# Reordering and re-lagging the ScalarE and TensorE stages of turn_pass

A Trainium2 kernel in raw Bass, reviewed for correctness before it was run.

## The reference

~~~python
import numpy as np
import jax
import jax.numpy as jnp
def _softmax(x, axis=-1):
    return jax.nn.softmax(x, axis=axis)
def _gelu(x):
    return jax.nn.gelu(x, approximate=True)
def _silu(x):
    return jax.nn.silu(x)
def _sigmoid(x):
    return jax.nn.sigmoid(x)
def _layernorm(x, axis=-1, eps=1e-05):
    m = jnp.mean(x, axis=axis, keepdims=True)
    v = jnp.var(x, axis=axis, keepdims=True)
    return (x - m) / jnp.sqrt(v + eps)
def _scatter_add(tgt, idx, src, axis=0):
    return tgt.at[idx].add(src)
def _segment_sum(src, seg, n):
    return jax.ops.segment_sum(src, seg, n)
kernel_name = 'mk_prb_d2_jaxref_r8_3534d8'
def setup_inputs(seed: int=0):
    np.random.seed(seed)
    _w = jnp.asarray
    def _L0_attn_setup():
        import jax, jax.numpy as jnp
        import numpy as np
        B, L, D1, D2, N = (4, 256, 128, 128, 512)
        key = jax.random.key(seed)
        k1, k2, k3 = jax.random.split(key, 3)
        inputs = jax.random.normal(k1, (B, L, D1), dtype=jnp.float32)
        key_param_tokens = jax.random.normal(k2, (N, D1), dtype=jnp.float32) * 0.02
        value_param_tokens = jax.random.normal(k3, (N, D2), dtype=jnp.float32) * 0.02
        return {'inputs': inputs, 'key_param_tokens': key_param_tokens, 'value_param_tokens': value_param_tokens}
    _L0_attn_in = _L0_attn_setup()
    def _L0_ffn_setup():
        import jax, jax.numpy as jnp
        import numpy as np
        H = 128
        I = 128
        E = 16
        K = 4
        LIMIT = 7.0
        ALPHA = 1.702
        EPS = 1e-05
        key = jax.random.key(seed)
        ks = jax.random.split(key, 8)
        x = jax.random.normal(ks[0], (2, 64, H), dtype=jnp.float32)
        norm_scale = jnp.ones((H,), dtype=jnp.float32)
        wg = jax.random.normal(ks[1], (H, E), dtype=jnp.float32) * 0.02
        bg = jax.random.normal(ks[2], (E,), dtype=jnp.float32) * 0.02
        w1 = jax.random.normal(ks[3], (E, H, 2 * I), dtype=jnp.float32) * 0.02
        b1 = jax.random.normal(ks[4], (E, 2 * I), dtype=jnp.float32) * 0.02
        w2 = jax.random.normal(ks[5], (E, I, H), dtype=jnp.float32) * 0.02
        b2 = jax.random.normal(ks[6], (E, H), dtype=jnp.float32) * 0.02
        return {'x': x, 'norm_scale': norm_scale, 'wg': wg, 'bg': bg, 'w1': w1, 'b1': b1, 'w2': w2, 'b2': b2}
    _L0_ffn_in = _L0_ffn_setup()
    def _L1_attn_setup():
        import jax, jax.numpy as jnp
        import numpy as np
        from jax.scipy.linalg import solve_triangular
        HID = 128
        H = 4
        D = HID // H
        P = H * D
        KW = 4
        C = 64
        EPS = 1e-05
        def _dwconv_silu(x, w):
            y = jax.lax.conv_general_dilated(x.transpose(0, 2, 1), w, window_strides=(1,), padding=[(KW - 1, 0)], feature_group_count=P, dimension_numbers=('NCH', 'OIH', 'NCH'))
            return jax.nn.silu(y).transpose(0, 2, 1)
        def _forward(x, Wq, Wk, Wv, Wb, conv_q_w, conv_k_w, conv_v_w, rms_w, Wo):
            B, L, _ = x.shape
            nc = L // C
            dt = x.dtype
            q = _dwconv_silu(x @ Wq, conv_q_w).reshape(B, L, H, D)
            k = _dwconv_silu(x @ Wk, conv_k_w).reshape(B, L, H, D)
            v = _dwconv_silu(x @ Wv, conv_v_w).reshape(B, L, H, D)
            q = q / jnp.linalg.norm(q, axis=-1, keepdims=True)
            k = k / jnp.linalg.norm(k, axis=-1, keepdims=True)
            beta = jax.nn.sigmoid(x @ Wb)
            def to_chunks(t):
                return t.transpose(0, 2, 1, 3).reshape(B, H, nc, C, D).transpose(2, 0, 1, 3, 4)
            Qc = to_chunks(q) * D ** (-0.5)
            Kc = to_chunks(k)
            Vc = to_chunks(v)
            Bc = beta.transpose(0, 2, 1).reshape(B, H, nc, C, 1).transpose(2, 0, 1, 3, 4)
            I32 = jnp.eye(C, dtype=jnp.float32)
            M = jnp.tril(jnp.ones((C, C), dt))
            def step(S, ch):
                Q, K, V, bt = ch
                Kb = K * bt
                Vb = V * bt
                A = jnp.eye(C, dtype=dt) + jnp.tril(jnp.einsum('bhcd,bhed->bhce', Kb, K), -1)
                T = solve_triangular(A.astype(jnp.float32), jnp.broadcast_to(I32, A.shape), lower=True).astype(dt)
                W = T @ Kb
                U = T @ Vb
                St = S.swapaxes(-1, -2)
                mid = U - W @ St
                O = Q @ St + jnp.einsum('bhcd,bhed->bhce', Q, K) * M @ mid
                S_new = S + mid.swapaxes(-1, -2) @ K
                return (S_new, O)
            S0 = jnp.zeros((B, H, D, D), dt)
            S, Os = jax.lax.scan(step, S0, (Qc, Kc, Vc, Bc))
            o = Os.transpose(1, 0, 3, 2, 4).reshape(B, L, H, D)
            o = o * jax.lax.rsqrt(jnp.mean(o * o, axis=-1, keepdims=True) + EPS) * rms_w
            o = o.reshape(B, L, P) @ Wo
            return (o, S)
        def _reference_tuple_inner(x, Wq, Wk, Wv, Wb, conv_q_w, conv_k_w, conv_v_w, rms_w, Wo):
            return _forward(x, Wq, Wk, Wv, Wb, conv_q_w, conv_k_w, conv_v_w, rms_w, Wo)
        key = jax.random.key(seed)
        ks = jax.random.split(key, 10)
        B, L = (4, 512)
        f32 = jnp.float32
        return {'x': jax.random.normal(ks[0], (B, L, HID), f32), 'Wq': jax.random.normal(ks[1], (HID, P), f32) * 0.02, 'Wk': jax.random.normal(ks[2], (HID, P), f32) * 0.02, 'Wv': jax.random.normal(ks[3], (HID, P), f32) * 0.02, 'Wb': jax.random.normal(ks[4], (HID, H), f32) * 0.02, 'conv_q_w': jax.random.normal(ks[5], (P, 1, KW), f32) * 0.2, 'conv_k_w': jax.random.normal(ks[6], (P, 1, KW), f32) * 0.2, 'conv_v_w': jax.random.normal(ks[7], (P, 1, KW), f32) * 0.2, 'rms_w': jnp.ones((D,), f32), 'Wo': jax.random.normal(ks[8], (P, HID), f32) * 0.02}
    _L1_attn_in = _L1_attn_setup()
    def _L1_ffn_setup():
        import jax, jax.numpy as jnp
        import numpy as np
        BLOCK = 16
        _GRID = jnp.array([0.0, 0.5, 1.0, 1.5, 2.0, 3.0, 4.0, 6.0], dtype=jnp.float32)
        _MID = jnp.array([0.25, 0.75, 1.25, 1.75, 2.5, 3.5, 5.0], dtype=jnp.float32)
        def fp4_quant_dequant(x):
            shape = x.shape
            xb = x.reshape(shape[:-1] + (shape[-1] // BLOCK, BLOCK))
            scale = jnp.max(jnp.abs(xb), axis=-1, keepdims=True) / 6.0
            scale = jnp.maximum(scale, jnp.float32(1e-12))
            xn = xb / scale
            idx = jnp.searchsorted(_MID, jnp.abs(xn))
            q = _GRID[idx] * jnp.sign(xn) * scale
            return q.reshape(shape)
        def fp4_linear(x, w):
            xq = fp4_quant_dequant(x)
            wq = fp4_quant_dequant(w)
            return jnp.einsum('bsk,nk->bsn', xq, wq)
        key = jax.random.key(seed)
        k1, k2, k3, k4 = jax.random.split(key, 4)
        H, I = (128, 352)
        x = jax.random.normal(k1, (4, 512, H), dtype=jnp.float32)
        w_gate = jax.random.normal(k2, (I, H), dtype=jnp.float32) * 0.02
        w_up = jax.random.normal(k3, (I, H), dtype=jnp.float32) * 0.02
        w_down = jax.random.normal(k4, (H, I), dtype=jnp.float32) * 0.02
        return {'x': x, 'w_gate': w_gate, 'w_up': w_up, 'w_down': w_down}
    _L1_ffn_in = _L1_ffn_setup()
    _d = {'L0_attn_inputs': _L0_attn_in['inputs'], 'L0_attn_key_param_tokens': _L0_attn_in['key_param_tokens'], 'L0_attn_value_param_tokens': _L0_attn_in['value_param_tokens'], 'L0_ffn_norm_scale': _L0_ffn_in['norm_scale'], 'L0_ffn_wg': _L0_ffn_in['wg'], 'L0_ffn_bg': _L0_ffn_in['bg'], 'L0_ffn_w1': _L0_ffn_in['w1'], 'L0_ffn_b1': _L0_ffn_in['b1'], 'L0_ffn_w2': _L0_ffn_in['w2'], 'L0_ffn_b2': _L0_ffn_in['b2'], 'L1_attn_Wq': _L1_attn_in['Wq'], 'L1_attn_Wk': _L1_attn_in['Wk'], 'L1_attn_Wv': _L1_attn_in['Wv'], 'L1_attn_Wb': _L1_attn_in['Wb'], 'L1_attn_conv_q_w': _L1_attn_in['conv_q_w'], 'L1_attn_conv_k_w': _L1_attn_in['conv_k_w'], 'L1_attn_conv_v_w': _L1_attn_in['conv_v_w'], 'L1_attn_rms_w': _L1_attn_in['rms_w'], 'L1_attn_Wo': _L1_attn_in['Wo'], 'L1_ffn_w_gate': _L1_ffn_in['w_gate'], 'L1_ffn_w_up': _L1_ffn_in['w_up'], 'L1_ffn_w_down': _L1_ffn_in['w_down']}
    _x0 = _d['L0_attn_inputs']
    _d['L0_attn_inputs'] = jax.random.normal(jax.random.fold_in(jax.random.key(seed), 1), (8, 1024, 128), dtype=_x0.dtype)
    del _x0
    return _d
def reference(L0_attn_inputs, L0_attn_key_param_tokens, L0_attn_value_param_tokens, L0_ffn_norm_scale, L0_ffn_wg, L0_ffn_bg, L0_ffn_w1, L0_ffn_b1, L0_ffn_w2, L0_ffn_b2, L1_attn_Wq, L1_attn_Wk, L1_attn_Wv, L1_attn_Wb, L1_attn_conv_q_w, L1_attn_conv_k_w, L1_attn_conv_v_w, L1_attn_rms_w, L1_attn_Wo, L1_ffn_w_gate, L1_ffn_w_up, L1_ffn_w_down):
    def _L0_attn_ref(inputs, key_param_tokens, value_param_tokens):
        import jax, jax.numpy as jnp
        import numpy as np
        B, L, D1, D2, N = (4, 256, 128, 128, 512)
        attn_weight = jnp.einsum('bld,nd->bln', inputs, key_param_tokens)
        n = attn_weight.shape[-1]
        l2 = jnp.sqrt(jnp.sum(attn_weight * attn_weight, axis=-1, keepdims=True))
        normed = attn_weight / l2 * jnp.sqrt(jnp.asarray(n, attn_weight.dtype))
        attn_weight = jax.nn.gelu(normed, approximate=False)
        return jnp.einsum('bln,nd->bld', attn_weight, value_param_tokens)
    def _L0_ffn_ref(x, norm_scale, wg, bg, w1, b1, w2, b2):
        import jax, jax.numpy as jnp
        import numpy as np
        H = 128
        I = 128
        E = 16
        K = 4
        LIMIT = 7.0
        ALPHA = 1.702
        EPS = 1e-05
        shape = x.shape
        xf = x.reshape(-1, shape[-1])
        xn = xf * jax.lax.rsqrt(jnp.mean(xf * xf, axis=-1, keepdims=True) + EPS) * norm_scale
        logits = xn @ wg + bg
        vals, idx = jax.lax.top_k(logits, K)
        gates = jax.nn.softmax(vals, axis=-1)
        gate_full = jnp.einsum('tke,tk->te', jax.nn.one_hot(idx, E, dtype=gates.dtype), gates)
        h = jnp.einsum('th,ehd->etd', xn, w1) + b1[:, None, :]
        a = jnp.minimum(h[..., ::2], LIMIT)
        b = jnp.clip(h[..., 1::2], -LIMIT, LIMIT)
        s = a * jax.nn.sigmoid(ALPHA * a) * (b + 1.0)
        y = jnp.einsum('eti,eih->eth', s, w2) + b2[:, None, :]
        t = jnp.einsum('eth,te->th', y, gate_full)
        return x + t.reshape(shape)
    def _L1_attn_ref(x, Wq, Wk, Wv, Wb, conv_q_w, conv_k_w, conv_v_w, rms_w, Wo):
        import jax, jax.numpy as jnp
        import numpy as np
        from jax.scipy.linalg import solve_triangular
        HID = 128
        H = 4
        D = HID // H
        P = H * D
        KW = 4
        C = 64
        EPS = 1e-05
        def _dwconv_silu(x, w):
            y = jax.lax.conv_general_dilated(x.transpose(0, 2, 1), w, window_strides=(1,), padding=[(KW - 1, 0)], feature_group_count=P, dimension_numbers=('NCH', 'OIH', 'NCH'))
            return jax.nn.silu(y).transpose(0, 2, 1)
        def _forward(x, Wq, Wk, Wv, Wb, conv_q_w, conv_k_w, conv_v_w, rms_w, Wo):
            B, L, _ = x.shape
            nc = L // C
            dt = x.dtype
            q = _dwconv_silu(x @ Wq, conv_q_w).reshape(B, L, H, D)
            k = _dwconv_silu(x @ Wk, conv_k_w).reshape(B, L, H, D)
            v = _dwconv_silu(x @ Wv, conv_v_w).reshape(B, L, H, D)
            q = q / jnp.linalg.norm(q, axis=-1, keepdims=True)
            k = k / jnp.linalg.norm(k, axis=-1, keepdims=True)
            beta = jax.nn.sigmoid(x @ Wb)
            def to_chunks(t):
                return t.transpose(0, 2, 1, 3).reshape(B, H, nc, C, D).transpose(2, 0, 1, 3, 4)
            Qc = to_chunks(q) * D ** (-0.5)
            Kc = to_chunks(k)
            Vc = to_chunks(v)
            Bc = beta.transpose(0, 2, 1).reshape(B, H, nc, C, 1).transpose(2, 0, 1, 3, 4)
            I32 = jnp.eye(C, dtype=jnp.float32)
            M = jnp.tril(jnp.ones((C, C), dt))
            def step(S, ch):
                Q, K, V, bt = ch
                Kb = K * bt
                Vb = V * bt
                A = jnp.eye(C, dtype=dt) + jnp.tril(jnp.einsum('bhcd,bhed->bhce', Kb, K), -1)
                T = solve_triangular(A.astype(jnp.float32), jnp.broadcast_to(I32, A.shape), lower=True).astype(dt)
                W = T @ Kb
                U = T @ Vb
                St = S.swapaxes(-1, -2)
                mid = U - W @ St
                O = Q @ St + jnp.einsum('bhcd,bhed->bhce', Q, K) * M @ mid
                S_new = S + mid.swapaxes(-1, -2) @ K
                return (S_new, O)
            S0 = jnp.zeros((B, H, D, D), dt)
            S, Os = jax.lax.scan(step, S0, (Qc, Kc, Vc, Bc))
            o = Os.transpose(1, 0, 3, 2, 4).reshape(B, L, H, D)
            o = o * jax.lax.rsqrt(jnp.mean(o * o, axis=-1, keepdims=True) + EPS) * rms_w
            o = o.reshape(B, L, P) @ Wo
            return (o, S)
        def _reference_tuple_inner(x, Wq, Wk, Wv, Wb, conv_q_w, conv_k_w, conv_v_w, rms_w, Wo):
            return _forward(x, Wq, Wk, Wv, Wb, conv_q_w, conv_k_w, conv_v_w, rms_w, Wo)
        return _reference_tuple_inner(x, Wq, Wk, Wv, Wb, conv_q_w, conv_k_w, conv_v_w, rms_w, Wo)[0]
    def _L1_ffn_ref(x, w_gate, w_up, w_down):
        import jax, jax.numpy as jnp
        import numpy as np
        BLOCK = 16
        _GRID = jnp.array([0.0, 0.5, 1.0, 1.5, 2.0, 3.0, 4.0, 6.0], dtype=jnp.float32)
        _MID = jnp.array([0.25, 0.75, 1.25, 1.75, 2.5, 3.5, 5.0], dtype=jnp.float32)
        def fp4_quant_dequant(x):
            shape = x.shape
            xb = x.reshape(shape[:-1] + (shape[-1] // BLOCK, BLOCK))
            scale = jnp.max(jnp.abs(xb), axis=-1, keepdims=True) / 6.0
            scale = jnp.maximum(scale, jnp.float32(1e-12))
            xn = xb / scale
            idx = jnp.searchsorted(_MID, jnp.abs(xn))
            q = _GRID[idx] * jnp.sign(xn) * scale
            return q.reshape(shape)
        def fp4_linear(x, w):
            xq = fp4_quant_dequant(x)
            wq = fp4_quant_dequant(w)
            return jnp.einsum('bsk,nk->bsn', xq, wq)
        gate = fp4_linear(x, w_gate)
        y = fp4_linear(x, w_up)
        h = jax.nn.silu(gate) * y
        return fp4_linear(h, w_down)
    x = L0_attn_inputs
    xn = _layernorm(x, axis=-1)
    x = x + _L0_attn_ref(xn, L0_attn_key_param_tokens, L0_attn_value_param_tokens) + _L0_ffn_ref(xn, L0_ffn_norm_scale, L0_ffn_wg, L0_ffn_bg, L0_ffn_w1, L0_ffn_b1, L0_ffn_w2, L0_ffn_b2)
    xn = _layernorm(x, axis=-1)
    x = x + _L1_attn_ref(xn, L1_attn_Wq, L1_attn_Wk, L1_attn_Wv, L1_attn_Wb, L1_attn_conv_q_w, L1_attn_conv_k_w, L1_attn_conv_v_w, L1_attn_rms_w, L1_attn_Wo) + _L1_ffn_ref(xn, L1_ffn_w_gate, L1_ffn_w_up, L1_ffn_w_down)
    return x
_drawn_inputs = setup_inputs
def setup_inputs(seed=0):
    import zlib
    import numpy as np
    out = dict(_drawn_inputs(seed))
    spreads = {'L0_ffn_norm_scale': (1.0, 0.6), 'L1_attn_rms_w': (1.0, 0.6)}
    factors = {'L0_ffn_wg': 7.468,
     'L0_ffn_bg': 8.0,
     'L0_ffn_w1': 8.0,
     'L0_ffn_b1': 8.0,
     'L0_ffn_w2': 7.92,
     'L0_ffn_b2': 8.0,
     'L1_attn_Wb': 20.336,
     'L1_ffn_w_gate': 8.0,
     'L1_ffn_w_up': 8.0,
     'L1_ffn_w_down': 8.0}
    for name, (base, spread) in spreads.items():
        noise = np.random.default_rng([zlib.crc32(name.encode()), seed]).standard_normal(out[name].shape)
        drawn = base * np.exp(spread * noise) if base else spread * noise
        out[name] = jnp.asarray(drawn.astype(out[name].dtype))
    for name, factor in factors.items():
        out[name] = (out[name] * factor).astype(out[name].dtype)
    return out
~~~

## The kernel before

This version passed the check below.

Parts that the change does not touch are left out, as marked.

~~~python
import math
from contextlib import ExitStack
import numpy as np
import concourse.bass as bass
from concourse import mybir
F32 = mybir.dt.float32
F32R = mybir.dt.float32r
BF16 = mybir.dt.bfloat16
I32 = mybir.dt.int32
ALU = mybir.AluOpType
ACT = mybir.ActivationFunctionType
AX = mybir.AxisListType.X
P = 128
BATCH, SEQ, DIM = 8, 1024, 128
TOKENS = BATCH * SEQ
TILE = 512
SUBS = TILE // P
TILES = TOKENS // TILE
NSUB = TOKENS // P
PARAMS = 512
PC = PARAMS // P
EXPERTS, TOPK = 16, 4
LIMIT, ALPHA = 7.0, 1.702
GLU_LIMIT = LIMIT / (1.0 + math.exp(-ALPHA * LIMIT))
EPS = 1e-5
HEADS, HD = 4, 32
TAPS = 4
CH = 32
FFN = 352
FP4 = 16
FCH = [(0, 128), (128, 128), (256, 96)]
GROUP = 128
GROUPS = SEQ // GROUP
NCH = BATCH * GROUP // CH
EXPONENT = 0x7F800000
# ... lines 36 to 55 left out
def wait_before_product(pe, passed, sem, value):
    pe.wait_ge(sem, value)
    pe.sem_inc(passed, 1)
def sweep(eng, tiles, stages, straight_steps=0):
    most = max(lag for lag, _ in stages)
    first = max(most + 2 + (most % 2), straight_steps)
# ... lines 62 to 102 left out
def two_blocks_kernel(nc, x, key, value, norm_scale, wg, bg, w1, b1, w2, b2,
                      Wq, Wk, Wv, Wb, conv_q, conv_k, conv_v, rms_w, Wo, w_gate, w_up, w_down, out):
    with ExitStack() as ctx:
        def keep(name, shape, dt=F32):
            return ctx.enter_context(nc.sbuf_tensor(name, shape, dt))
        def scratch(name, shape, dt=F32):
            return nc.dram_tensor(name, shape, dt, kind="Internal").ap()
# ... lines 110 to 143 left out
        with ExitStack() as front:
            def hold(name, shape, dt=F32):
                return front.enter_context(nc.sbuf_tensor(name, shape, dt))
# ... lines 147 to 150 left out
            with nc.sbuf_tensor("xsT", [P, TOKENS], F32) as xsT, \
                    nc.sbuf_tensor("logits", [P, NSUB, EXPERTS], F32) as logits, \
                    nc.sbuf_tensor("top", [P, NSUB, 8], F32) as top:
# ... lines 154 to 160 left out
def setup_pass(nc, w, x, key, value, norm_scale, wg, bg, w1, b1, w2, b2,
               Wq, Wk, Wv, Wb, conv_q, conv_k, conv_v, rms_w, Wo, w_gate, w_up, w_down):
    with ExitStack() as ctx:
        def sb(name, shape, dt=F32):
            return ctx.enter_context(nc.sbuf_tensor(name, shape, dt))
        def sem(name):
            w["setup_sems"].append(ctx.enter_context(nc.semaphore(name)))
# ... lines 168 to 188 left out
        ps = [ctx.enter_context(nc.psum_tensor(f"setup_ps{i}", [P, 512], F32)) for i in range(7)]
# ... lines 190 to 277 left out
                chain.step(dve.reciprocal(var[:, :], diff[:, :]))
                chain.step(dve.tensor_tensor(w["rr"][:, :], var[:, :], w["rs"][:, :], ALU.mult))
                chain = Chain(dve, chain_sem, 0)
                dve.wait_ge(act_loaded, act_loads)
                chain.step(dve.tensor_scalar(w["wo"][:, :], wo_raw[:, :], rms_col[:, 0:1], None, ALU.mult))
                flat = "p c d -> p (c d)"
                fp4(dve, chain, gu_raw[:, :, :].rearrange(flat), gu_q[:, :, :].rearrange(flat),
                    gu_inv[:, :], gu_scale[:, :], gu_tmp[:, :, :].rearrange(flat), 48).then_inc(gu_ready, 1)
                fp4(dve, chain, down_raw[:, :], down_q[:, :], down_inv[:, :], down_scale[:, :],
                    down_tmp[:, :], FFN // FP4).then_inc(down_ready, 1)
                dve.wait_ge(loaded, sp_loads)
                dve.wait_ge(filled, 3 + 2 * HEADS)
                w1_split = w1_raw[:, :, :].rearrange("p e (i s) -> p e s i", s=2)
                dve.tensor_copy(w["ident16"][:, :], w["ident"][:, :]).then_inc(chain_sem, 1)
                chain.n += 1
                for s in range(2):
                    dve.tensor_scalar(w["w1"][:, :, s, :], w1_split[:, :, s, :], scale_col[:, 0:1], None,
                                      ALU.mult).then_inc(chain_sem, 1)
                    chain.n += 1
                dve.tensor_scalar(w["gram_wg"][:, DIM:], wg_raw[:, :], scale_col[:, 0:1], None,
                                  ALU.mult).then_inc(chain_sem, 1)
                chain.n += 1
                for i in range(2):
                    dve.wait_ge(turned, 1 + i)
                    dve.tensor_copy(w["wgu"][:, i, :], ps[3 + i][:, 0:FFN]).then_inc(taken, 1)
                dve.wait_ge(turned, 3)
                for c, (at, n) in enumerate(FCH):
                    dve.tensor_copy(w["wd"][0:n, c, :], ps[5][0:n, P * c:P * c + P]).then_inc(taken, 1)
                dve.wait_ge(turned, 4)
                dve.tensor_copy(w["keyT"][:, :], ps[0][:, :]).then_inc(taken, 1)
                dve.wait_ge(turned, 5)
                dve.tensor_copy(w["gram_wg"][:, 0:DIM], ps[1][:, 0:DIM]).then_inc(taken, 1)
                dve.wait_ge(turned, 6)
                dve.tensor_copy(w["b1"][:, 0, :], ps[2][:, 0:EXPERTS]).then_inc(taken, 1)
                dve.tensor_scalar(w["b1"][:, 1, :], ps[2][:, EXPERTS:2 * EXPERTS], 1.0, None,
                                  ALU.add).then_inc(taken, 1)
                dve.wait_ge(taken, 9)
            @block.tensor
            def _(pe):
                pe.wait_ge(filled, 3 + 2 * HEADS)
                ident = w["ident"]
                pe.wait_ge(gu_ready, 1)
                for i in range(2):
                    for c, (at, n) in enumerate(FCH):
                        mm = pe.transpose(ps[3 + i][:, at:at + n], gu_q[0:n, 3 * i + c, :], ident[0:n, 0:n])
                    mm.then_inc(turned, 1)
                pe.wait_ge(down_ready, 1)
                for c, (at, n) in enumerate(FCH):
                    mm = pe.transpose(ps[5][0:n, P * c:P * c + P], down_q[:, at:at + n], ident[:, :])
                mm.then_inc(turned, 1)
                pe.wait_ge(loaded, sp_loads)
                for c in range(PC):
                    mm = pe.transpose(ps[0][:, P * c:P * c + P], key_rows[:, c, :], ident[:, :])
                mm.then_inc(turned, 1)
                for c in range(PC):
                    mm = pe.matmul(ps[1][:, 0:DIM], key_rows[:, c, :], key_rows[:, c, :], start=(c == 0),
                                   stop=(c == PC - 1))
                mm.then_inc(turned, 1)
                b1_split = b1_raw[:, :].rearrange("e (i s) -> e s i", s=2)
                for s in range(2):
                    mm = pe.transpose(ps[2][:, EXPERTS * s:EXPERTS * s + EXPERTS], b1_split[:, s, :],
                                      ident[0:EXPERTS, 0:EXPERTS])
                mm.then_inc(turned, 1)
def nc_block(nc):
    def run(build):
        with nc.Block() as block:
            build(block)
    return run
def variance(dve, chain, st, mean, var, diff, tmp):
    me, m2e, mo, m2o = (st[:, :, k] for k in (1, 2, 4, 5))
    chain.step(dve.tensor_tensor(mean[:, :], me, mo, ALU.add))
    chain.step(dve.tensor_scalar(mean[:, :], mean[:, :], 0.5, None, ALU.mult))
    chain.step(dve.tensor_tensor(diff[:, :], me, mo, ALU.subtract))
    chain.step(dve.scalar_tensor_tensor(out=diff[:, :], in0=diff[:, :], scalar=0.25, in1=diff[:, :], op0=ALU.mult,
                                        op1=ALU.mult))
    chain.step(dve.tensor_tensor(tmp[:, :], m2e, m2o, ALU.add))
    chain.step(dve.scalar_tensor_tensor(out=var[:, :], in0=tmp[:, :], scalar=1.0 / DIM, in1=diff[:, :],
                                        op0=ALU.mult, op1=ALU.add))
def turn_pass(nc, w, f):
    with ExitStack() as ctx:
        def sb(name, shape, dt=F32):
            return ctx.enter_context(nc.sbuf_tensor(name, shape, dt))
        def sem(name):
            return ctx.enter_context(nc.semaphore(name))
        xm = [sb(f"xm{i}", [P, SUBS, DIM]) for i in range(2)]
        mT = [sb(f"mT{i}", [P, TILE]) for i in range(2)]
        zx = [sb(f"zx{i}", [P, SUBS, DIM]) for i in range(2)]
        xs = [sb(f"xs{i}", [P, SUBS, DIM]) for i in range(2)]
        lg = [sb(f"lg{i}", [P, SUBS, EXPERTS]) for i in range(2)]
        top = [sb(f"top8_{i}", [P, SUBS, 8]) for i in range(2)]
        l2 = [sb(f"l2_{i}", [P, SUBS]) for i in range(2)]
        root = [sb(f"root{i}", [P, SUBS]) for i in range(2)]
        inv = [sb(f"inv{i}", [P, SUBS]) for i in range(2)]
        nmean = sb("nmean", [P, NSUB])
        one_rs = sb("one_rs", [P, NSUB])
        tr = [ctx.enter_context(nc.psum_tensor(f"turn_m{i}", [P, TILE], F32)) for i in range(2)]
        zl = [ctx.enter_context(nc.psum_tensor(f"turn_z{i}", [P, 2, 512], F32)) for i in range(2)]
        trs = [ctx.enter_context(nc.psum_tensor(f"turn_s{i}", [P, TILE], F32)) for i in range(2)]
        xm_ready, m_turned, m_kept, m_static = sem("xm_ready"), sem("m_turned"), sem("m_kept"), sem("m_static")
        z_ready, z_read, l2_ready, rooted = sem("z_ready"), sem("z_read"), sem("l2_ready"), sem("l2_rooted")
        xs_ready, s_turned, s_kept = sem("xs_ready"), sem("s_turned"), sem("s_kept")
        chain_sem, pre, acc_done, lg_done = sem("turn_chain"), sem("turn_pre"), sem("acc_done"), sem("lg_done")
        acc = w["acc"]
        scale_chain = sem("turn_scale_chain")
        CHAIN = 2
        @nc_block(nc)
        def _(block):
            @block.vector
            def _(dve):
                dve.tensor_scalar(one_rs[:, :], w["rs"][:, :], 1.0, None, ALU.add).then_inc(pre, 1)
                dve.scalar_tensor_tensor(out=nmean[:, :], in0=w["mean"][:, :], scalar=-1.0, in1=w["rs"][:, :],
                                         op0=ALU.mult, op1=ALU.mult).then_inc(pre, 1)
                dve.wait_ge(pre, 2)
                def centre(t, u):
                    wait_free(dve, m_turned, t, 1)
                    wait_free(dve, xs_ready, t, 1)
                    wait_free(dve, z_read, t, 4)
                    for j in range(SUBS):
                        col = SUBS * t + j
                        dve.tensor_scalar(xm[u][:, j, :], acc[:, bass.ds(col, 1), :].rearrange("p a d -> p (a d)"),
                                          w["mean"][:, bass.ds(col, 1)], w["rr"][:, bass.ds(col, 1)],
                                          ALU.subtract, ALU.mult).then_inc(xm_ready, 1)
                def norms(t, u):
                    chain = Chain(dve, chain_sem, t * CHAIN)
                    dve.wait_ge(z_ready, t + 1)
                    wait_free(dve, l2_ready, t, 1)
                    wait_free(dve, lg_done, t, 1)
                    z = zl[u][:, :, 0:2 * (DIM + EXPERTS)].rearrange("p a (b k) -> p a b k", b=2)
                    for a in range(2):
                        last = dve.tensor_tensor(zx[u][:, 2 * a:2 * a + 2, :], z[:, a, :, 0:DIM],
                                                 xm[u][:, 2 * a:2 * a + 2, :], ALU.mult)
                        last.then_inc(z_read, 1)
                        dve.tensor_tensor(lg[u][:, 2 * a:2 * a + 2, :], z[:, a, :, DIM:],
                                          w["bg"][:, :].unsqueeze(1).to_broadcast([P, 2, EXPERTS]),
                                          ALU.add).then_inc(z_read, 1)
                    dve.wait_ge(z_read, 4 * (t + 1))
                    dve.tensor_reduce(l2[u][:, :], zx[u][:, :, :], AX, ALU.add).then_inc(l2_ready, 1)
                    for j in range(SUBS):
                        last = dve.max(top[u][:, j, :], lg[u][:, j, :])
                    chain.step(last)
                    dve.tensor_copy(f["logits"][:, bass.ds(SUBS * t, SUBS), :], lg[u][:, :, :]).then_inc(lg_done, 1)
                    chain.step(dve.tensor_copy(f["top"][:, bass.ds(SUBS * t, SUBS), :], top[u][:, :, :]))
                def scale(t, u):
                    chain = Chain(dve, scale_chain, t)
                    dve.wait_ge(rooted, t + 1)
                    chain.step(dve.reciprocal(inv[u][:, :], root[u][:, :]))
                    wait_free(dve, s_turned, t, 1)
                    dve.scalar_tensor_tensor(out=xs[u][:, :, :], in0=xm[u][:, :, :], scalar=float(PARAMS) ** 0.5,
                                             in1=inv[u][:, :].unsqueeze(2).to_broadcast([P, SUBS, DIM]),
                                             op0=ALU.mult, op1=ALU.mult).then_inc(xs_ready, 1)
                sweep(dve, TILES, [(0, centre), (1, norms), (1, scale)])
                dve.wait_ge(lg_done, TILES)
            @block.scalar
            def _(act):
                def keep_m(t, u):
                    act.wait_ge(m_turned, t + 1)
                    act.activation(f["xmT"][:, bass.ds(TILE * t, TILE)], tr[u][:, :], ACT.Copy).then_inc(m_kept, 1)
                def static_copy(t, u):
                    wait_free(act, z_ready, t, 1)
                    act.activation(mT[u][:, :], tr[u][:, :], ACT.Copy).then_inc(m_static, 1)
                def residual(t, u):
                    act.wait_ge(xm_ready, (t + 1) * SUBS)
                    for j in range(SUBS):
                        col = SUBS * t + j
                        row = acc[:, bass.ds(col, 1), :].rearrange("p a d -> p (a d)")
                        act.activation(row, row, ACT.Identity, scale=one_rs[:, bass.ds(col, 1)],
                                       bias=nmean[:, bass.ds(col, 1)]).then_inc(acc_done, 1)
                def take_root(t, u):
                    act.wait_ge(l2_ready, t + 1)
                    wait_free(act, xs_ready, t, 1)
                    act.activation(root[u][:, :], l2[u][:, :], ACT.Sqrt).then_inc(rooted, 1)
                def keep_s(t, u):
                    act.wait_ge(s_turned, t + 1)
                    act.activation(f["xsT"][:, bass.ds(TILE * t, TILE)], trs[u][:, :], ACT.Copy).then_inc(s_kept, 1)
                act.wait_ge(pre, 2)
                sweep(act, TILES, [(2, keep_s), (0, keep_m), (0, static_copy), (1, take_root), (0, residual)])
                act.wait_ge(acc_done, NSUB)
                act.wait_ge(s_kept, TILES)
            @block.tensor
            def _(pe):
                def turn_m(t, u):
                    pe.wait_ge(xm_ready, (t + 1) * SUBS)
                    wait_free(pe, m_kept, t, 1)
                    wait_free(pe, m_static, t, 1)
                    for j in range(SUBS):
                        mm = pe.transpose(tr[u][:, P * j:P * j + P], xm[u][:, j, :], w["ident"][:, :])
                    mm.then_inc(m_turned, 1)
                def project_z(t, u):
                    pe.wait_ge(m_static, t + 1)
                    wait_free(pe, z_read, t, 4)
                    n = DIM + EXPERTS
                    for j in range(SUBS):
                        mm = pe.matmul(zl[u][:, j // 2, (j % 2) * n:(j % 2) * n + n], mT[u][:, P * j:P * j + P],
                                       w["gram_wg"][:, :], start=True, stop=True)
                    mm.then_inc(z_ready, 1)
                def turn_s(t, u):
                    pe.wait_ge(xs_ready, t + 1)
                    wait_free(pe, s_kept, t, 1)
                    for j in range(SUBS):
                        mm = pe.transpose(trs[u][:, P * j:P * j + P], xs[u][:, j, :], w["ident"][:, :])
                    mm.then_inc(s_turned, 1)
                sweep(pe, TILES, [(0, turn_m), (0, project_z), (1, turn_s)])
def tokens_pass(nc, w, f):
    with ExitStack() as ctx:
        def sb(name, shape, dt=F32):
            return ctx.enter_context(nc.sbuf_tensor(name, shape, dt))
        def sem(name):
            return ctx.enter_context(nc.semaphore(name))
        gel = [sb(f"gel{i}", [P, PC, TILE]) for i in range(2)]
        full = [P, NSUB, EXPERTS]
        above, ties, cum, cum2 = sb("above", full), sb("ties", full), sb("cum", full), sb("cum2", full)
        room = sb("room", [P, NSUB])
        gate_tile = [sb(f"gate_tile{i}", [P, SUBS, EXPERTS]) for i in range(2)]
        gateT = [sb(f"gateT{i}", [EXPERTS, TILE]) for i in range(2)]
        ps_w = [ctx.enter_context(nc.psum_tensor(f"tok_w{i}", [P, TILE], F32)) for i in range(4)]
        ps_o = [ctx.enter_context(nc.psum_tensor(f"tok_o{i}", [P, SUBS, DIM], F32)) for i in range(2)]
        ps_g = [ctx.enter_context(nc.psum_tensor(f"tok_g{i}", [EXPERTS, TILE], F32)) for i in range(2)]
        scored, gelued, mixed, added = sem("scored"), sem("gelued"), sem("mixed"), sem("tok_added")
        chain_sem, exped, to_exp, parted = sem("gate_chain"), sem("gate_exped"), sem("gate_to_exp"), sem("parted")
        gate_copied, g_turned, g_kept = sem("gate_copied"), sem("g_turned"), sem("g_kept")
        g_stored = [sem(f"gate_stored{i}") for i in range(2)]
        acc, logits, top = w["acc"], f["logits"], f["top"]
        @nc_block(nc)
        def _(block):
            @block.vector
            def _(dve):
                chain = Chain(dve, chain_sem, 0)
                spread = lambda a: a.unsqueeze(2).to_broadcast(full)
                fourth = spread(top[:, :, TOPK - 1])
                def find_fourth():
                    chain.step(dve.tensor_tensor(above[:, :, :], logits[:, :, :], fourth, ALU.is_gt))
                    chain.step(dve.tensor_tensor(ties[:, :, :], logits[:, :, :], fourth, ALU.is_equal))
                    chain.step(dve.tensor_reduce(room[:, :], above[:, :, :], AX, ALU.add))
                    chain.step(dve.tensor_scalar(room[:, :], room[:, :], -1.0, float(TOPK), ALU.mult, ALU.add))
                def count_ties():
                    a, b = ties, cum
                    for k in range(4):
                        d = 1 << k
                        dve.tensor_tensor(b[:, :, d:], a[:, :, d:], a[:, :, 0:EXPERTS - d], ALU.add)\
                           .then_inc(chain_sem, 1)
                        chain.n += 1
                        chain.step(dve.tensor_copy(b[:, :, 0:d], a[:, :, 0:d]))
                        a, b = b, (cum2 if b is cum else cum)
                def choose():
                    rank, ranked = cum2, cum
                    chain.step(dve.tensor_tensor(ranked[:, :, :], rank[:, :, :], spread(room[:, :]), ALU.is_le))
                    chain.step(dve.tensor_tensor(ties[:, :, :], ties[:, :, :], ranked[:, :, :], ALU.mult))
                    chain.step(dve.tensor_tensor(above[:, :, :], above[:, :, :], ties[:, :, :], ALU.add))
                    dve.tensor_tensor(cum[:, :, :], logits[:, :, :], spread(top[:, :, 0]), ALU.subtract)\
                       .then_inc(to_exp, 1)
                def share():
                    dve.wait_ge(exped, 1)
                    chain.step(dve.tensor_tensor(cum2[:, :, :], cum2[:, :, :], above[:, :, :], ALU.mult))
                    chain.step(dve.tensor_reduce(room[:, :], cum2[:, :, :], AX, ALU.add))
                    chain.step(dve.reciprocal(room[:, :], room[:, :]))
                    chain.step(dve.tensor_tensor(cum2[:, :, :], cum2[:, :, :], spread(room[:, :]), ALU.mult))
                def gates(t, u):
                    for tile, piece in enumerate((find_fourth, count_ties, choose, share)):
                        if isinstance(t, int) and t == tile:
                            piece()
                def gate_copy(t, u):
                    wait_free(dve, g_turned, t, 1)
                    dve.tensor_copy(gate_tile[u][:, :, :], cum2[:, bass.ds(SUBS * t, SUBS), :])\
                       .then_inc(gate_copied, 1)
                def keep_g(t, u):
                    dve.wait_ge(g_turned, t + 1)
                    wait_sent(dve, g_stored, t, u, 16)
                    dve.tensor_copy(gateT[u][:, :], ps_g[u][:, :]).then_inc(g_kept, 1)
                def add(t, u):
                    dve.wait_ge(mixed, t + 1)
                    row = acc[:, bass.ds(SUBS * t, SUBS), :]
                    dve.tensor_tensor(row, row, ps_o[u][:, :, :], ALU.add).then_inc(added, 1)
                sweep(dve, TILES, [(0, gates), (4, gate_copy), (5, keep_g), (2, add)])
                dve.wait_ge(added, TILES)
            @block.scalar
            def _(act):
                def exponential(t, u):
                    if isinstance(t, int) and t == 3:
                        act.wait_ge(to_exp, 1)
                        act.activation(cum2[:, :, :], cum[:, :, :], ACT.Exp).then_inc(exped, 1)
                def gelu(t, u):
                    wait_free(act, mixed, t, 1)
                    for c in range(PC):
                        act.wait_ge(scored, t * PC + c + 1)
                        act.activation(gel[u][:, c, :], ps_w[c][:, :], ACT.Gelu).then_inc(gelued, 1)
                sweep(act, TILES, [(0, exponential), (0, gelu)], straight_steps=4)
            @block.tensor
            def _(pe):
                def score(t, u):
                    for c in range(PC):
                        if not (isinstance(t, int) and t == 0):
                            pe.wait_ge(gelued, (t - 1) * PC + c + 1)
                        pe.matmul(ps_w[c][:, :], w["keyT"][:, P * c:P * c + P],
                                  f["xsT"][:, bass.ds(TILE * t, TILE)], start=True, stop=True).then_inc(scored, 1)
                def turn_gates(t, u):
                    wait_free(pe, g_kept, t, 1)
                    pe.wait_ge(gate_copied, t + 1)
                    for j in range(SUBS):
                        mm = pe.transpose(ps_g[u][:, P * j:P * j + P], gate_tile[u][:, j, :], w["ident"][:, :])
                    mm.then_inc(g_turned, 1)
                def mix(t, u):
                    pe.wait_ge(gelued, (t + 1) * PC)
                    wait_free(pe, added, t, 1)
                    for j in range(SUBS):
                        for c in range(PC):
                            mm = pe.matmul(ps_o[u][:, j, :], gel[u][:, c, P * j:P * j + P], w["value"][:, c, :],
                                           start=(c == 0), stop=(c == PC - 1))
                    mm.then_inc(mixed, 1)
                sweep(pe, TILES, [(0, score), (5, turn_gates), (1, mix)])
            @block.sync
            def _(sp):
                def store_g(t, u):
                    sp.wait_ge(g_kept, t + 1)
                    sp.dma_start(f["gate"][:, bass.ds(TILE * t, TILE)], gateT[u][:, :]).then_inc(g_stored[u], 16)
                sweep(sp, TILES, [(5, store_g)])
                for u in range(2):
                    sp.wait_ge(g_stored[u], 16 * TILES // 2)
def experts_pass(nc, w, f):
    with ExitStack() as ctx:
        def sb(name, shape, dt=F32):
            return ctx.enter_context(nc.sbuf_tensor(name, shape, dt))
        def sem(name):
            return ctx.enter_context(nc.semaphore(name))
        b_raw = [sb(f"b_raw{i}", [P, TILE]) for i in range(2)]
        glu_a = [sb(f"glu_a{i}", [P, TILE]) for i in range(4)]
        w1_hi = sb("w1_hi", [P, EXPERTS, 2, DIM], F32R)
        w1_lo = sb("w1_lo", [P, EXPERTS, 2, DIM], F32R)
        gate_row = [sb(f"gate_row{i}", [P, TILE]) for i in range(4)]
        gates = [sb(f"gates{i}", [EXPERTS, TILE]) for i in range(2)]
        yT = sb("yT", [P, TILE])
        row_loaded, gates_loaded = [sem(f"row_loaded{i}") for i in range(4)], [sem(f"gates_loaded{i}") for i in range(2)]
        y_copied, y_turned = sem("y_copied"), sem("y_turned")
        x_hi = [sb(f"x_hi{i}", [P, TILE], F32R) for i in range(2)]
        x_lo = [sb(f"x_lo{i}", [P, TILE], F32R) for i in range(2)]
        w1_hi_ready, w1_lo_ready = sem("w1_hi_ready"), sem("w1_lo_ready")
        x_hi_ready, x_lo_ready = sem("x_hi_ready"), sem("x_lo_ready")
        ps_a = [ctx.enter_context(nc.psum_tensor(f"moe_a{i}", [P, TILE], F32)) for i in range(2)]
        ps_b = [ctx.enter_context(nc.psum_tensor(f"moe_b{i}", [P, TILE], F32)) for i in range(2)]
        ps_y = [ctx.enter_context(nc.psum_tensor(f"moe_y{i}", [P, SUBS, DIM], F32)) for i in range(2)]
        up_a, up_b, biased = sem("up_a"), sem("up_b"), sem("biased")
        b_copied, b_cut, a_glu = sem("b_copied"), sem("b_cut"), sem("a_glu")
        multiplied, weighted, down, added = sem("multiplied"), sem("weighted"), sem("down"), sem("moe_added")
        counted = sem("moe_counted")
        acc = w["acc"]
        E = EXPERTS
        def before(t, e, k):
            if e >= k:
                return t, e - k
            return None if isinstance(t, int) and t == 0 else (t - 1, e - k + E)
        def tiles(step, tail, eng):
            def tile(t, u, more=True):
                for e in range(E):
                    step(t, u, e, more)
            tile(0, 0)
            tile(1, 1)
            with eng.Fori(1, TILES // 2 - 1) as i:
                for u in range(2):
                    tile(2 * i + u, u)
            tile(TILES - 2, 0)
            tile(TILES - 1, 1, False)
            tail()
        @nc_block(nc)
        def _(block):
            @block.sync
            def _(sp):
                def step(t, parity, e, more):
                    n, cols = t * E + e, bass.ds(TILE * t, TILE)
                    if e == 0:
                        wait_free(sp, biased, t, 1)
                        sp.dma_start(gates[parity][:, :], f["gate"][:, cols]).then_inc(gates_loaded[parity], 16)
                    if before(t, e, 4):
                        sp.wait_ge(weighted, n - 3)
                    sp.dma_start(gate_row[e % 4][:, :], f["gate"][e:e + 1, cols].to_broadcast([P, TILE]))\
                      .then_inc(row_loaded[e % 4], 16)
                tiles(step, lambda: None, sp)
            @block.tensor
            def _(pe):
# ... lines 655 to 808 left out
def project_pass(nc, w, kept):
    with ExitStack() as ctx:
        def sb(name, shape, dt=F32):
            return ctx.enter_context(nc.sbuf_tensor(name, shape, dt))
        def sem(name):
            return ctx.enter_context(nc.semaphore(name))
        HIST = TAPS - 1
        NT = TILE // CH
# ... lines 817 to 822 left out
        QG = TILE // FP4
# ... lines 824 to 838 left out
        ps_n = ctx.enter_context(nc.psum_tensor("prj_n", [P, TILE], F32))
        ps_q = ctx.enter_context(nc.psum_tensor("prj_q", [P, TILE], F32))
        ps_k = [ctx.enter_context(nc.psum_tensor(f"prj_{i}", [P, TILE], F32)) for i in range(4)]
# ... lines 842 to 852 left out
        def _(block):
# ... lines 854 to 859 left out
            def _(dve):
# ... lines 861 to 952 left out
                def lower_n(t, u):
                    dve.wait_ge(nT_ready, t + 1)
                    wait_free(dve, convolved, t, 4)
                    dve.tensor_tensor(nT_lo[u][:, HIST:], ps_n[:, :], nT_hi[u][:, HIST:], ALU.subtract)\
                       .then_inc(nT_lo_ready, 1)
                sweep(dve, TILES, [(2, heads_turn), (0, quant_max), (2, heads_sum(0)),
                                   (0, quant_scale), (2, heads_sum(1)), (0, quant_invert), (2, heads_scale),
                                   (0, quant_divide), (1, gate(0)), (0, lower_n), (0, quant_add), (1, gate(1)),
                                   (0, quant_subtract), (1, gate(2)), (0, quant_multiply), (2, heads_invert), (2, heads_divide(0)), (2, heads_divide(1)), (2, heads_back)])
            @block.scalar
            def _(act):
# ... lines 964 to 1016 left out
                act.wait_ge(shift_ready, 1)
                sweep(act, TILES, [(0, normalise), (2, square), (0, keep_n), (1, squash((0,))), (0, size), (1, squash((1,))), (1, squash((2, 3))), (2, norm), (0, keep_past), (0, keep_q)])
            @block.tensor
            def _(pe):
# ... lines 1021 to 1057 left out
                pe.wait_ge(weights_lo, 2)
                sweep(pe, TILES, [(1, lambda t, u: convolve(t, u, (0,))), (0, turn), (1, lambda t, u: convolve(t, u, (1, 2))), (1, betas), (0, turn_q)])
            @block.sync
            def _(sp):
# ... lines 1062 to 1064 left out
                def store(t, u):
# ... lines 1066 to 1069 left out
                    sp.dma_start(kept["kq"][:, :, cols], kq_out[u][:, :, :]).then_inc(stored[u], 16)
                sweep(sp, TILES, [(0, store_q), (2, store)])
                for u in range(2):
                    sp.wait_ge(q_stored[u], 16 * TILES // 2)
                    sp.wait_ge(stored[u], 48 * TILES // 2)
def delta_pass(nc, w, kept):
    with ExitStack() as ctx:
        def sb(name, shape, dt=F32):
            return ctx.enter_context(nc.sbuf_tensor(name, shape, dt))
        def sem(name):
            return ctx.enter_context(nc.semaphore(name))
        def ps(name, shape):
            return ctx.enter_context(nc.psum_tensor(name, shape, F32))
        CG = GROUP // CH
        HB = BATCH // 2
# ... lines 1085 to 1094 left out
        S = [sb(f"S{h}", [P, HB, HD]) for h in range(2)]
        ST = [sb(f"ST{h}", [P, HB, HD]) for h in range(2)]
# ... lines 1097 to 1109 left out
        STEPS = 2 * CG
        GRAM_PLACES = {0: (0, 1, 2, 3)}
# ... lines 1112 to 1114 left out
        SPLIT_FROM = 120
        SOLVED = [2 * sum(len(pieces(i)) for i in range(j)) for j in range(CH)]
        SOLVE = SOLVED[CH - 1]
# ... lines 1118 to 1341 left out
def finish_pass(nc, w, kept, out):
    with ExitStack() as ctx:
        def sb(name, shape, dt=F32):
            return ctx.enter_context(nc.sbuf_tensor(name, shape, dt))
        def sem(name):
            return ctx.enter_context(nc.semaphore(name))
        def ps(name, shape):
            return ctx.enter_context(nc.psum_tensor(name, shape, F32))
        NT = TILE // CH
        NB = FFN // FP4
# ... lines 1352 to 1382 left out
        def _(block):
# ... lines 1384 to 1387 left out
            def _(sp):
# ... lines 1389 to 1394 left out
                def store(t, u):
                    sp.wait_ge(final, t + 1)
                    sp.dma_start(out.rearrange("b s d -> (b s) d").rearrange("(j p) d -> p j d", p=P)
                                 [:, bass.ds(SUBS * t, SUBS), :], result[u][:, :, :]).then_inc(stored[u], 16)
                sweep(sp, TILES, [(0, load), (2, store)])
                for u in range(2):
                    sp.wait_ge(stored[u], 16 * TILES // 2)
            @block.tensor
            def _(pe):
# ... lines 1404 to 1420 left out
                def project(t, u):
# ... lines 1422 to 1430 left out
                    mm.then_inc(down, 1)
                sweep(pe, TILES, [(2, turn_h), (0, lambda t, u: up_proj(t, u, (0, 1))), (2, project),
                                  (0, lambda t, u: up_proj(t, u, (2, 3)))])
            @block.scalar
            def _(act):
# ... lines 1436 to 1463 left out
                act.wait_ge(c_set, 1)
                sweep(act, TILES, [(1, square_o), (2, copy_h), (1, root_o), (0, lambda t, u: silu(t, u, (0, 1))),
                                   (1, size_h), (0, lambda t, u: silu(t, u, (2, 3)))])
            @block.vector
            def _(dve):
# ... lines 1469 to 1545 left out
                def finish(t, u):
                    dve.wait_ge(down, t + 1)
                    wait_sent(dve, stored, t, u, 16)
                    dve.tensor_tensor(result[u][:, :, :], acc[:, bass.ds(SUBS * t, SUBS), :], ps_f[:, :, :],
                                      ALU.add).then_inc(final, 1)
                sweep(dve, TILES, [(1, turn_o), (1, join), (1, sum_o), (1, max_h), (1, mean_o), (1, scale_h),
                                   (1, invert_h), (1, divide_h(0)), (1, divide_h(1)), (1, negate_h),
                                   (1, invert_o), (1, divide_o), (1, back_o), (1, add_h(0)), (2, finish), (1, add_h(1)),
                                   (1, subtract_h(0)), (1, subtract_h(1)), (1, multiply_h(0)), (1, multiply_h(1))])
_INS = ["L0_attn_inputs", "L0_attn_key_param_tokens", "L0_attn_value_param_tokens", "L0_ffn_norm_scale", "L0_ffn_wg",
# ... lines 1556 to 1558 left out
def kernel(**inputs):
# ... lines 1560 to 1563 left out
    for name in _INS:
        a = np.ascontiguousarray(inputs[name])
        arrays[f"in_{name}"] = a
        args.append(nc.dram_tensor(f"in_{name}", a.shape, mybir.dt.from_np(a.dtype), kind="ExternalInput").ap())
    args.append(nc.dram_tensor("out_0", (BATCH, SEQ, DIM), F32, kind="ExternalOutput").ap())
# ... lines 1569 to 1572 left out
~~~

## The change

The change reschedules the pass that centres the tokens, transposes them, projects them onto the Gram and router matrix, and transposes the scaled rows. On ScalarE the copy that feeds the projection comes first in each trip, and the copy of the scaled transpose moves to the end with lag 3. On TensorE the projection runs one trip behind the first transpose and the second transpose two trips behind, so the tensor engine should not stall on a copy made in the same trip.

~~~diff
--- before.py
+++ after.py
@@ -449,9 +449,9 @@
                 def keep_s(t, u):
                     act.wait_ge(s_turned, t + 1)
                     act.activation(f["xsT"][:, bass.ds(TILE * t, TILE)], trs[u][:, :], ACT.Copy).then_inc(s_kept, 1)
                 act.wait_ge(pre, 2)
-                sweep(act, TILES, [(2, keep_s), (0, keep_m), (0, static_copy), (1, take_root), (0, residual)])
+                sweep(act, TILES, [(0, static_copy), (0, keep_m), (1, take_root), (0, residual), (3, keep_s)])
                 act.wait_ge(acc_done, NSUB)
                 act.wait_ge(s_kept, TILES)
             @block.tensor
             def _(pe):
@@ -475,9 +475,9 @@
                     wait_free(pe, s_kept, t, 1)
                     for j in range(SUBS):
                         mm = pe.transpose(trs[u][:, P * j:P * j + P], xs[u][:, j, :], w["ident"][:, :])
                     mm.then_inc(s_turned, 1)
-                sweep(pe, TILES, [(0, turn_m), (0, project_z), (1, turn_s)])
+                sweep(pe, TILES, [(1, project_z), (0, turn_m), (2, turn_s)])
 def tokens_pass(nc, w, f):
     with ExitStack() as ctx:
         def sb(name, shape, dt=F32):
             return ctx.enter_context(nc.sbuf_tensor(name, shape, dt))
~~~

## The check

The check is the build for the chip, then a run in the instruction-level simulator with its race detector on. The run must end, and the outputs must be finite and agree with the reference within bounds. The ways it can end:

A. it passes
B. a data race: two accesses to the same memory (SBUF, PSUM or DRAM) that nothing orders, a PSUM bank conflict among them
C. a semaphore race: a wait that different increments can meet, or an increment or clear that is not ordered with a wait and can change what the wait sees
D. deadlock or hang: instructions wait on each other for ever, whether the build finds the cycle, the simulator stops, or the run times out
E. NaN or inf turns up in an output or on the way
F. wrong values: finite, but they differ from the reference by more than the check allows
G. a read of memory that was never written or still holds another tile's data, or an access out of bounds
H. the build refuses the kernel: no space, an operand or instruction that the hardware rules do not allow, or a check of the builder such as low-precision accumulation
I. the chip stops the program with an error

## The review, before the run

Only the two `sweep` lists in `turn_pass` change. Each stage's waits stay as they were, so the question is which orderings came from list position rather than from a semaphore.

**`tr[u]` (PSUM), least trusted.** TensorE writes it in `turn_m` and signals `m_turned`. ScalarE reads it twice, in `keep_m` and in `static_copy`.
- `keep_m` has `act.wait_ge(m_turned, t + 1)`.
- `static_copy` has only `wait_free(act, z_ready, t, 1)`, which frees `mT[u]` for rewriting and says nothing about `tr[u]`.
- In the old list `(0, keep_m), (0, static_copy)`, ScalarE had already passed the `m_turned` wait for the same t. The new list puts `static_copy` first, so that cover is gone.

Trip 0: ScalarE passes `act.wait_ge(pre, 2)` and issues `static_copy(0)`. By its use elsewhere, `wait_free` does not wait for the first two tiles. VectorE has only just begun `centre(0)`, and TensorE is held at `xm_ready >= 4`. ScalarE therefore reads `tr[0]` before the transposes write it. `turn_m(0)` has no live wait on `m_static` either, so nothing orders the read against the four writes in either direction.

Steady state: `static_copy(t)` waits for z_ready >= t-1, meaning `project_z(t-2)` is done. In the new TensorE list that projection runs in trip t-1, ahead of `turn_m(t-1)`. It cannot imply `turn_m(t)`. The other waits ScalarE passed in trip t-1 are m_turned >= t, l2_ready >= t-1, xs_ready >= t-3, xm_ready >= 4t and s_turned >= t-3. None implies m_turned >= t+1.

The pair is a ScalarE read and a TensorE write of the same bank and partitions. The PSUM page of the Trainium skill says two engines on one bank and quadrant at once is a collision that hardware does not arbitrate.

Were the race not reported, `mT` would hold stale bytes: an earlier pass's PSUM contents for the first tiles, then tile t-2. `m_static` would release `project_z` onto them, giving wrong norms and logits. In the first trips this is also a read of another tensor's leftovers, or of unwritten columns, so a stale-read check could speak before the detector sees the write.

**Checked and found safe:**
- `mT[u]`: `project_z` waits m_static >= t+1; rewriting waits z_ready >= t-1.
- `tr[u]` reuse: `turn_m` waits on both `m_kept` and `m_static` >= t-1.
- `zl[u]`: `project_z` waits z_read >= 4(t-1); `norms` increments it four times per tile.
- `xm[u]`: `centre` waits on `m_turned`, `xs_ready` and `z_read`, covering its transpose, scale and product readers. `residual` reads `acc`, not `xm`.
- `xs[u]`: `scale` waits s_turned >= t-1, now met by `turn_s(t-2)`, which TensorE runs in trip t, one trip before VectorE runs `scale(t)`.
- `trs[u]`: `turn_s(t)` waits s_kept >= t-1; `keep_s(t-2)` runs in ScalarE trip t+1 and `turn_s(t)` in TensorE trip t+2.
- `acc`: `residual` follows all four `xm_ready` increments of its tile.

**Deadlock.** In trip k, `project_z(k-1)` needs `static_copy(k-1)` from ScalarE trip k-1. `turn_m(k)` needs `centre(k)`, which comes before `norms(k-1)` on VectorE. `norms(k-1)` needs `project_z(k-1)`, which comes before `turn_m(k)` on TensorE. `take_root(k-1)` needs `norms(k-1)`, and `scale(k-1)` then needs `take_root(k-1)`. No cycle.

**Counts.** Each semaphore still gets the same total from one engine: 16 for `s_kept`, 64 for `acc_done`. The larger lags only lengthen the ramp and tail; lag 5 is already in use in `tokens_pass`. Shapes, dtypes and allocations do not change.

Chances: A 2%, B 68%, C 1%, D 2%, E 5%, F 5%, G 16%, H 1%, I 0%.

Forecast: B

## The result

The version read memory that it had not written, or went out of bounds.

~~~text
RuntimeError: Attempt to read data for psum tensor turn_m0 (id: 8) accessed memory that's potentially conflicting with
  - setup_ps0 (line 189, 
~~~

## The repair

A later version passed the same check. Against the failing version:

~~~diff
--- before.py
+++ after.py
@@ -427,18 +427,19 @@
                                              op0=ALU.mult, op1=ALU.mult).then_inc(xs_ready, 1)
                 sweep(dve, TILES, [(0, centre), (1, norms), (1, scale)])
                 dve.wait_ge(lg_done, TILES)
             @block.scalar
             def _(act):
                 def keep_m(t, u):
                     act.wait_ge(m_turned, t + 1)
                     act.activation(f["xmT"][:, bass.ds(TILE * t, TILE)], tr[u][:, :], ACT.Copy).then_inc(m_kept, 1)
                 def static_copy(t, u):
+                    act.wait_ge(m_turned, t + 1)
                     wait_free(act, z_ready, t, 1)
                     act.activation(mT[u][:, :], tr[u][:, :], ACT.Copy).then_inc(m_static, 1)
                 def residual(t, u):
                     act.wait_ge(xm_ready, (t + 1) * SUBS)
                     for j in range(SUBS):
                         col = SUBS * t + j
                         row = acc[:, bass.ds(col, 1), :].rearrange("p a d -> p (a d)")
                         act.activation(row, row, ACT.Identity, scale=one_rs[:, bass.ds(col, 1)],
                                        bias=nmean[:, bass.ds(col, 1)]).then_inc(acc_done, 1)
~~~

## Why

The fault is the new position of `static_copy` in the ScalarE list, together with a wait it never had. `static_copy` reads `tr[u]`, which TensorE fills in `turn_m`. Its only wait was `wait_free(act, z_ready, t, 1)`, which protects the destination `mT[u]` and says nothing about the source.

Before the change the list ran `(0, keep_m), (0, static_copy)`. `keep_m` begins with `act.wait_ge(m_turned, t + 1)`, and ScalarE takes its instructions in order, so that wait covered the next stage for the same tile. The change puts `(0, static_copy)` first. For tile t, nothing ScalarE has passed by then implies `m_turned >= t + 1`.

Order of events for the first tile:
- ScalarE passes `act.wait_ge(pre, 2)` and goes to `static_copy(0)`. The `wait_free` there cannot hold at tile 0. `project_z(0)` itself waits for `m_static`, so a wait that held would have hung the passing version too.
- VectorE has its own `dve.wait_ge(pre, 2)` and then must issue the four `tensor_scalar` instructions of `centre(0)`.
- TensorE stands at `pe.wait_ge(xm_ready, (t + 1) * SUBS)`, that is, at 4. No transpose has written `tr[0]`.
- ScalarE reads `tr[0][:, :]`.

`tr[0]` is the tensor `turn_m0`. The message says a read of `turn_m0` touched memory potentially conflicting with `setup_ps0 (line 189`. Counting from the omission marks, line 189 of the listing is `ps = [... f"setup_ps{i}" ... for i in range(7)]` in `setup_pass`. The bytes under `turn_m0` still counted as that earlier tensor's, since nothing had written them under the new name. In the printed part of `setup_pass`, `setup_ps0` is used for the transposed key rows.

The message names neither the engine nor the instruction. Only two stages read `tr`. `keep_m` has the `m_turned` wait, and the repair touches only `static_copy`, so `static_copy` is the reader.

The repair adds one line to `static_copy`: `act.wait_ge(m_turned, t + 1)`. `m_turned` is incremented by the last of the four transposes of tile t, so the read now follows the writes of the same tile, on every trip. The opposite direction was already closed: `turn_m` has `wait_free(pe, m_static, t, 1)`, so `tr[u]` is not overwritten before its copy. This is a cure: it supplies the missing producer-to-consumer order for every tile. After it, the same wait in `keep_m` is met at once and is harmless.

The rest of the change stays as it was in the repaired version, which passed: the TensorE list `[(1, project_z), (0, turn_m), (2, turn_s)]` and the lag of 3 for `keep_s`. Neither is at fault. Moving `keep_m` back in front of `static_copy` would restore the old cover; not run.

The evidence leaves some points open. The message is cut off. The run stopped at this read, so whether the race detector would also have reported the ScalarE read against the TensorE writes is not shown. The bodies of `sweep` and `wait_free` are left out above. That later tiles could have read tile t-2 out of the same buffer follows from the waits, but was not run.

## On a chip

Yes, by the code: at the first tile `static_copy` would copy leftover PSUM contents into `mT`, at later tiles it could copy those of tile t-2, and `project_z` would turn them into wrong norms and router logits. The PSUM page of the Trainium skill says the memory keeps its data between uses, and that a ScalarE read meeting a TensorE write in one bank and quadrant is not arbitrated: it raises an error and mostly returns wrong data. Not run on a chip.

## The review in hindsight

The review named the cause: `static_copy` lost the cover of `keep_m`'s `m_turned` wait. It followed trip 0 to the point where ScalarE reads `tr[0]` before the transposes. It then chose B, with G at 16%.

The misstep is in how it used its own sentence: "so a stale-read check could speak before the detector sees the write." It had just shown that at trip 0 the read comes first, with TensorE still held at `xm_ready >= 4`. At that moment there is no racing write to report, only a read of bytes nobody had written as `turn_m0`.

The printed code also pointed to whose bytes they were, though the lines that call the passes are left out. `setup_pass` opens seven `setup_ps{i}` tensors of `[P, 512]` in an `ExitStack` that closes with the pass, and `tr` is the first PSUM allocation in `turn_pass`. Following the first read one step further would have put G ahead of B.

## What to carry to other kernels

When the stages of an in-order engine are reordered, list for each stage the buffers it reads and find the wait on each producer inside that stage. A wait that sits in a neighbouring stage protects only while the neighbour stays in front. A wait that frees the destination does not by itself order the source. If such a read can come before the buffer's first write, and the buffer reuses an earlier pass's memory, the stale-read check may stop the run first.
